# A change to a kernel

A Trainium2 kernel in raw Bass. Each change is traced through the code before it is run; then its result is given, and at the end why.

## The inputs

From the reference program:

~~~python
kernel_name = 'mk_xattn_seq_d1_seqx_r2_51e4e8'
~~~

The reference program's inputs, by name, type and shape:

~~~text
x: float32 [4, 2048, 640]
ctx_768: float32 [4, 154, 384]
L0_xattn_Wq: float32 [640, 640]
L0_xattn_Wk: float32 [384, 640]
L0_xattn_Wv: float32 [384, 640]
L0_xattn_Wq_ca: float32 [4, 640]
L0_xattn_Wk_ca: float32 [384, 640]
L0_xattn_Wv_ca: float32 [384, 640]
L0_xattn_Wout: float32 [640, 640]
L0_xattn_b_out: float32 [640]
~~~

## The kernel

This version passes the check below. Parts that the changes do not touch are left out, as marked.

~~~python
from contextlib import ExitStack
import numpy as np
import concourse.bass as bass
from concourse import mybir
F32 = mybir.dt.float32
F32R = mybir.dt.float32r
ACT = mybir.ActivationFunctionType
ALU = mybir.AluOpType
AX_X = mybir.AxisListType.X
B, S, HID = 4, 2048, 640
HEADS, DH = 8, 80
CAD, TOK, CTX = 384, 4, 154
KEYS = CTX - TOK
SCALE = float(DH) ** -0.5
P = 128
KT = HID // P
CT = CAD // P
CHUNK = 512
CHUNKS = S // CHUNK
ST = CHUNK // P
NST = S // P
VW = DH + 1
REM = KEYS - P
GRP = 4
KR = 120
VT = HEADS * KEYS // KR
VT_HALF = VT // 2
V_HEADS = [sorted({f // KEYS for f in (KR * n, KR * n + KR - 1)}) for n in range(VT_HALF)]
V_ORDER = [0, VT_HALF - 1, 3, 1, 2]
V_SHARED = [n for n in range(VT_HALF) if len(V_HEADS[n]) == 2]
ENC_W = max(KR * n % KEYS for n in range(VT_HALF)) + KR
HT = HEADS * TOK
HALF = HID // 2
BH = B * HT
ROW_OF = np.linspace(0, CAD - 1, S).astype(np.int64)
WIN0 = [int(ROW_OF[CHUNK * i]) for i in range(CHUNKS)]
WIN = max(int(ROW_OF[CHUNK * i + CHUNK - 1]) - WIN0[i] + 1 for i in range(CHUNKS))
TILE_HEADS = [[h for h in range(HEADS) if h * DH < (j + 1) * P and (h + 1) * DH > j * P] for j in range(KT)]
PAIRS = [(j, h) for j in range(KT) for h in TILE_HEADS[j]]
PAIR_AT = {jh: n for n, jh in enumerate(PAIRS)}
BANK_HEADS = [[0, 1, 2], [3, 4, 5], [6, 7]]
def score_runs():
    runs = []
    for bank, heads in enumerate(BANK_HEADS):
        for j in range(KT):
            own = [h for h in TILE_HEADS[j] if h in heads]
            if own:
                runs.append((bank, j, own[0], len(own)))
    return runs
RUNS = score_runs()
SLOTS = S // P
def turns():
    order = []
    for s in range(SLOTS):
        c, t = divmod(s, ST)
        ahead = c + 1 < CHUNKS
        order += [("p", s, 0), ("p", s, 1)]
        if s == 1:
            order.append(("gather", 0))
        if ahead and t == ST - 1:
            order += [("q", c + 1, j) for j in range(KT)]
        if ahead and t == GATHER_AT:
            order.append(("gather", c + 1))
    used, copied, use, bank = [0, 0], [0, 0], {}, 1
    for name in order:
        bank = 1 - bank
        use[name] = (bank, used[bank], copied[bank])
# ... lines 68 to 70 left out
X_AT = [[0, 1], [2], [3, 4], []]
GATHER_AT = 2
T_USE, T_USED, T_COPIED = turns()
T_HIGH = {}
# ... lines 75 to 77 left out
T_HIGHS = len(T_HIGH)
START = 1
GX = CHUNKS * KT
XC_LOADS = 4
XC_AT = [3, 3, 4, 4]
XT_RING = 9
XT_FIRST = 7
XT_STORES = [sum(m % XT_RING == n for m in range(KT, GX)) for n in range(XT_RING)]
XT_NTH = [sum(k % XT_RING == m % XT_RING for k in range(KT, m + 1)) for m in range(GX)]
Q0_MM = 3 * KT
RUNG = 16
DIFF = TOK - 1
YW = HEADS * DIFF
GYW = YW + TOK
SW = GYW + 1
PHASES, GROUPS = 2, 4
UNITS = CHUNKS * CT * GROUPS
M_BANKS = 3
T_BANK = 2
E_BUFS = 2
UNITS_EARLY = 6
def unit_order():
    early, late = [], []
    for q in range(CHUNKS):
        units = [(ct, r) for ct in range(CT) for r in range(GROUPS)]
        early += [(0, q, ct, r) for ct, r in units]
        n = UNITS_EARLY if q + 2 < CHUNKS else 0
        early += [(1, q, ct, r) for ct, r in units[:n]]
        late += [(1, q, ct, r) for ct, r in units[n:]]
    order = []
    for n, (rows, others) in enumerate(ROW_CHOICES):
        order.append(next(u for wanted in (rows, others) for u in late if u[3] in wanted and u not in order))
    return early + order, len(early)
UNITS_STEP = [3, 2, 3, 2, 3, 2, 2, 3, 2, 3, 2, 3, 2, 2, 0, 0]
LOW_ROWS, HIGH_ROWS = (0, 1), (2, 3)
ROW_CHOICES = [((2,), (3,)), ((3,), (2,))]
for _units in UNITS_STEP:
    ROW_CHOICES += [(HIGH_ROWS, LOW_ROWS)] * (_units // 2)
    ROW_CHOICES += [((n,), LOW_ROWS + HIGH_ROWS) for n in range(_units - _units // 2)]
UNIT_ORDER, PHASE0_UNITS = unit_order()
AFTER_TURNED, AFTER_PRODUCTS, AFTER_QUERIES = range(3)
TRIPLES = {8: (AFTER_TURNED, AFTER_QUERIES), 9: (AFTER_PRODUCTS,), 10: (AFTER_TURNED,), 11: (AFTER_TURNED,), 12: (AFTER_TURNED,),
           13: (AFTER_TURNED, AFTER_QUERIES), 14: (AFTER_PRODUCTS,), 15: (AFTER_TURNED,), 16: (AFTER_TURNED,), 17: (AFTER_TURNED,),
           18: (AFTER_TURNED, AFTER_QUERIES), 19: (AFTER_PRODUCTS,), 20: (AFTER_TURNED,)}
UNITS_BEFORE_SPLIT = 12
Y_SHARED = (0,)
Q0_FILL = [0] * 6 + [3, 0, 4, 3, 2, 1, 2, 4, 4, 2, 2, 3, 4, 4, 1]
Q0_ENDS = (6, 12, 17)
Q0_SPLIT, Q0_TURNED, Q0_TRIPLE = 9, 3, 5
UNREAD = 4
UNREAD_SUMS, UNREAD_SETUP = 3, 4
ALL_RUNS = range(7)
RUNS_IN = {(0, 14): ((0, 0),), (0, 15): ((0, 1),), (1, 0): ((0, 2),), (1, 1): ((0, 3),), (1, 2): ((0, 4),), (1, 3): ((0, 5), (0, 6)),
           (1, 10): ((1, 0),), (1, 11): ((1, 1), (1, 2)), (1, 12): ((1, 3), (1, 4)), (1, 13): ((1, 5),), (1, 14): ((1, 6),)}
TURN_CA1, TURN_Z0, FIRST_EXP = 14, 8, 6
def xt_slot(m):
    return (m + XT_FIRST) % XT_RING
def turned_pieces():
    order = []
    for m in range(GX):
        order.append(("x", m))
        if m > KT and m % KT == 2:
            order.append(("g", m // KT - 1))
    return order + [("g", CHUNKS - 1)]
PIECES = turned_pieces()
E_W = GROUPS * CAD
MOVED_BANK = M_BANKS - 1
MOVED = PHASE0_UNITS // M_BANKS
def constants():
    ident = np.eye(P, dtype=np.float32)
    head_of = np.zeros((P, KT, HEADS), np.float32)
    for j in range(KT):
        for p in range(P):
            head_of[p, j, (j * P + p) // DH] = 1
    block_of = np.zeros((1, 1), np.float32)
    pick = np.zeros((CHUNKS, WIN, CHUNK), np.float32)
    for s in range(S):
        pick[s // CHUNK, ROW_OF[s] - WIN0[s // CHUNK], s % CHUNK] = 1
    rem_of = np.zeros((KR, len(V_SHARED), 2), np.float32)
# ... lines 157 to 165 left out
    def __init__(self, eng, sem, rounds, per_round):
        self.eng, self.sem, self.base, self.per_round, self.n = eng, sem, rounds * per_round, per_round, 0
    def done(self, instruction):
        instruction.then_inc(self.sem, 1)
        self.n += 1
        self.eng.wait_ge(self.sem, self.base + self.n)
    def close(self):
        assert self.n == self.per_round, (self.n, self.per_round)
def cross_attention(nc, x, ctx, Wq, Wk, Wv, Wq_ca, Wk_ca, Wv_ca, Wout, b_out,
                    c_ident, c_head_of, c_block_of, c_pick, c_rem_of, c_last_row, c_hi_lo, c_spread, out):
    with ExitStack() as stack:
        def sb(name, shape, dt=F32):
            return stack.enter_context(nc.sbuf_tensor(name, shape, dt))
        def sem(name):
            return stack.enter_context(nc.semaphore(name))
        ident = sb("ident", [P, P])
        head_of = sb("head_of", [P, KT, HEADS])
        rem_of = sb("rem_of", [KR, len(V_SHARED), 2])
        hi_lo = sb("hi_lo", [P, 2])
# ... lines 185 to 187 left out
        vw2_all = nc.dram_tensor("vw2_all", (3, B * HT, HID), F32, kind="Internal").ap()
        gyw_b = sb("gyw_b", [P, len(PAIRS), GYW])
        gyw_all = nc.dram_tensor("gyw_all", (B, P, len(PAIRS) * GYW), F32, kind="Internal").ap()
        xc = sb("xc", [P, 2 * ST, HID])
        xt_h, xt_l = sb("xt_h", [P, KT, CHUNK], F32R), sb("xt_l", [P, KT, CHUNK], F32R)
        xt_raw = xt_l[:, :, :].bitcast(F32)
        xt_all = nc.dram_tensor("xt_all", (B * CHUNKS, P, KT * CHUNK), F32, kind="Internal").ap()
        y_all = sb("y_all", [P, NST, HEADS, SW + 3])
        y_flat = y_all[:, :, :, :].rearrange("p s h n -> p (s h n)")
        wk = y_flat[:, 0:CT * HID].rearrange("p (k n) -> p k n", k=CT)
        wv = y_flat[:, CT * HID:2 * CT * HID].rearrange("p (k n) -> p k n", k=CT)
# ... lines 199 to 202 left out
        ca_mat = sb("ca_mat", [P, PHASES, CAD], F32R)
        gst = sb("gst", [P, ST, HEADS, RUNG])
        unit_max = sb("unit_max", [P, PHASES, CT * GROUPS, CHUNKS])
        row_max = sb("row_max", [P, CT, GROUPS])
        ssum = sb("ssum", [P, CAD])
        z_rec = sb("z_rec", [WIN, CHUNKS * GROUPS])
        z_norm = sb("z_norm", [WIN, CHUNKS * GROUPS, YW])
        s2_diff = sb("s2_diff", [WIN, 2, CHUNKS, YW])
        s2 = sb("s2", [WIN, CHUNKS, HT])
        s2_max = sb("s2_max", [WIN, CHUNKS * HEADS])
        p2 = sb("p2", [WIN, CHUNKS, HT])
        p2_parts = sb("p2_parts", [WIN, CHUNKS, 3, HT], F32R)
        pick = sb("pick", [WIN, CHUNK], F32R)
        pick_all = nc.dram_tensor("pick_all", (CHUNKS, WIN, CHUNK), F32, kind="Internal").ap()
# ... lines 217 to 219 left out
        qt_h, qt_l = sb("qt_h", [P, KT, CHUNK], F32R), sb("qt_l", [P, KT, CHUNK], F32R)
        neg_max = sb("neg_max", [P, 2, HEADS])
        o_rec = sb("o_rec", [P, HEADS])
        ot = sb("ot", [P, 2, 2, HID], F32R)
        moved_maxima = sb("moved_maxima", [P, CHUNK])
# ... lines 225 to 235 left out
        assert E_BUFS * E_W <= at
        probs = work[:, at:at + HEADS * KEYS]
        assert at + HEADS * KEYS <= XT_RING * CHUNK
        e_buf = [work[:, n * E_W:(n + 1) * E_W].rearrange("p (j c) -> p j c", j=GROUPS) for n in range(E_BUFS)]
        xt = work[:, 0:XT_RING * CHUNK].rearrange("p (k s) -> p k s", k=XT_RING)
# ... lines 241 to 246 left out
        raw_flat = xc[:, KT:, :].rearrange("p t n -> p (t n)")
        gyw_raw = raw_flat[:, 0:B * len(PAIRS) * GYW].rearrange("p (b n k) -> p b n k", b=B, n=len(PAIRS))
        m2_at = B * len(PAIRS) * GYW
        m2_diff = raw_flat[:, m2_at:m2_at + KT * B * YW].rearrange("p (j b n) -> p j b n", j=KT, b=B)
        m2_full_sb = o_norm
        k2_bd = probs_t[:, 0:KT, :]
# ... lines 253 to 260 left out
        ps_t = stack.enter_context(nc.psum_tensor("ps_t", [P, 2, 512], F32))
        ps_s = stack.enter_context(nc.psum_tensor("ps_s", [P, 3, 512], F32))
        ps_w = stack.enter_context(nc.psum_tensor("ps_w", [P, 3, 512], F32))
        ps_t_flat = ps_t[:, :, :].rearrange("p a b -> p (a b)")
        ps_s_flat = ps_s[:, :, :].rearrange("p a b -> p (a b)")
        ps_w_flat = ps_w[:, :, :].rearrange("p a b -> p (a b)")
        su_small_in, su_misc_in, su_ca_in, su_wq_in, su_wout_in = (
            sem("su_small_in"), sem("su_misc_in"), sem("su_ca_in"), sem("su_wq_in"), sem("su_wout_in"))
# ... lines 269 to 276 left out
        dve_setup, dve_ca, dve_split, dve_max, dve_z, dve_p2, dve_tile = (
            sem("dve_setup"), sem("dve_ca"), sem("dve_split"), sem("dve_max"), sem("dve_z"), sem("dve_p2"),
            sem("dve_tile"))
# ... lines 280 to 287 left out
        xt_in, xt_high, xt_ready = sem("xt_in"), sem("xt_high"), sem("xt_ready")
        gx_turned, xt_copied, gx_used, g_split, gt_full, g_ready = (
            sem("gx_turned"), sem("xt_copied"), sem("gx_used"), sem("g_split"), sem("gt_full"),
            sem("g_ready"))
        y_copied = [sem("y_copied0"), sem("y_copied1")]
        max_full, max_free, max_moved, cst_max, ca_full, ca_ready = (
            sem("max_full"), sem("max_free"), sem("max_moved"), sem("cst_max"), sem("ca_full"), sem("ca_ready"))
# ... lines 295 to 308 left out
        stored = [sem("stored0"), sem("stored1")]
        x_rows = x.rearrange("b (c t p) n -> (b c) p t n", t=ST, p=P)
        out_rows = out.rearrange("b (n p) h -> (b n) p h", p=P)
        KV_LOADS = 5
        block = stack.enter_context(nc.Block())
        def bank_of(use):
            return T_USE[use][0]
        def filled(b, use):
            return b * T_USED[T_USE[use][0]] + T_USE[use][1] + 1
        def before(b, use):
            return START + b * T_COPIED[T_USE[use][0]] + T_USE[use][2]
        def copied(b, use):
            return before(b, use) + 1
        piece_bank = {piece: ps_t[:, n % 2, :] for n, piece in enumerate(PIECES)}
        vw2_banks = [ps_w[:, 2, 0:HALF], ps_t[:, 0, 0:HALF]]
        score_banks = [ps_w[:, 0:2, 0:CAD], ps_t[:, 0:2, 0:CAD]]
        q0_banks = [ps_w[:, 2, :], ps_w[:, 2, :], ps_w[:, 2, :], ps_w[:, 0, :], ps_w[:, 2, :]]
        sums = ps_w[:, 2, 0:CAD]
# ... lines 327 to 331 left out
        def gy(bank):
            return ps_w[:, bank, 0:2 * HEADS * GYW].rearrange("p (t h n) -> p t h n", t=2, h=HEADS)
        def v_psum(n):
            wide = 2 * len(V_HEADS[n]) * DH
            bank = {1: ps_w[:, 0, :], 2: ps_w[:, 1, :], 3: ps_s[:, 2, :]}.get(n, ps_t[:, 1, :])
            at = 2 * DH if n == VT_HALF - 1 else 0
            return bank[0:KR, at:at + wide].rearrange("p (r n) -> p r n", r=2)
        def unit(u):
            return (*UNIT_ORDER[u], ps_s[:, u % M_BANKS, :])
        @block.sync
        def _(sp):
# ... lines 343 to 349 left out
            for b in range(B):
                def load_x(i, k):
                    sp.dma_start(xc[:, k * ST:(k + 1) * ST, :],
                                 x_rows[bass.ds(b * CHUNKS + i, 1)].rearrange("a p t n -> p (a t) n")).then_inc(xc_in[k], 16)
# ... lines 354 to 382 left out
                for i in range(CHUNKS):
                    if i:
                        for kt in range(KT):
                            m = i * KT + kt
                            sp.wait_ge(xt_copied, b * GX + m + 1)
                            sp.dma_start(xt_all[bass.ds(b * CHUNKS + i, 1), :, kt * CHUNK:(kt + 1) * CHUNK].rearrange(
                                "a p n -> p (a n)"), xt[:, xt_slot(m), :]).then_inc(xt_stored[m % XT_RING], 16)
                    sp.wait_ge(gx_turned, b * GX + (i + 1) * KT)
                    load_x((i + 2) % CHUNKS, i % 2)
                def load_xt(c):
                    sp.dma_start(xt_raw.rearrange("p k s -> p (k s)"),
                                 xt_all[bass.ds(b * CHUNKS + c, 1)].rearrange("a p n -> p (a n)")).then_inc(xt_in, 16)
                def load_pick(c):
                    use = ("gather", c - 1)
                    sp.wait_ge(t_full[bank_of(use)], filled(b, use))
                    sp.dma_start(pick[:, :].bitcast(F32), pick_all[c]).then_inc(pick_in, 16)
# ... lines 399 to 403 left out
                for c in range(1, CHUNKS):
# ... lines 405 to 414 left out
                    if c > 1:
                        sp.wait_ge(y_ready, START + b * SLOTS + (c - 1) * ST)
                        load_x(c, c % 2)
                    if c == 1:
                        load_pick(c)
        @block.tensor
        def _(pe):
            def mm(out, lhs, rhs, start, stop):
                return nc.tensor.matmul(out, lhs, rhs, start=start, stop=stop, skip_group_check=True)
            def mm3(out, lhs_h, lhs_l, rhs_h, rhs_l, start, stop):
                mm(out, lhs_h, rhs_h, start, False)
                mm(out, lhs_h, rhs_l, False, False)
                return mm(out, lhs_l, rhs_h, False, stop)
            def turned(out, in_):
                k = in_.shape[0]
                return nc.tensor.transpose(out, in_, ident[0:k, 0:k])
            def turn_wq(dst, j):
                for k in range(KT):
                    last = turned(dst[:, k * P:(k + 1) * P], stage_w[:, k, j * P:(j + 1) * P])
                last.then_inc(wq_turned, 1)
# ... lines 435 to 467 left out
            def turn_x(k, kt, bank, full):
                for t in range(ST):
                    last = turned(bank[:, t * P:(t + 1) * P], xc[:, k * ST + t, kt * P:(kt + 1) * P])
                last.then_inc(full, 1)
            def turn_ctx(b):
                pe.wait_ge(kv_in, 16 * KV_LOADS * (b + 1))
                for c in range(CT):
                    turned(ps_s[:, 2, c * KEYS:c * KEYS + P], ctx_in[:, 0, c * P:(c + 1) * P])
                    turned(ps_s[:, 2, c * KEYS + P:(c + 1) * KEYS], ctx_in[0:REM, 1, c * P:(c + 1) * P])
                for c in range(CT):
                    last = turned(ps_t[:, 1, c * TOK:(c + 1) * TOK], ca_rows4[:, c * P:(c + 1) * P])
                last.then_inc(enc_full, 1)
# ... lines 480 to 484 left out
            for b in range(B):
# ... lines 486 to 517 left out
                def products(i, kt):
                    pe.wait_ge(xt_copied, b * GX + i * KT + kt + 1)
                    if kt == 0 and i == 0:
                        pe.wait_ge(vals_ready, VT_HALF * (b + 1))
# ... lines 522 to 525 left out
                    if kt == 0 and i:
                        for bank in range(2):
                            pe.wait_ge(y_copied[bank], b * CHUNKS + i)
                    h0, hs, n0 = TILE_HEADS[kt][0], len(TILE_HEADS[kt]), PAIR_AT[(kt, TILE_HEADS[kt][0])]
                    for t in range(ST):
                        at = t % 2 * HEADS * GYW + h0 * GYW
                        last = mm(ps_w[:, t // 2, at:at + hs * GYW], xt[:, xt_slot(i * KT + kt), t * P:(t + 1) * P],
                                  gyw_b[:, n0:n0 + hs, :].rearrange("p n k -> p (n k)"), kt == 0 and t % 2 == 0, kt == KT - 1)
                    last.then_inc(gx_used, 1)
                def piece_free(piece):
                    n = PIECES.index(piece)
                    if n >= 2:
                        kind, old = PIECES[n - 2]
                        if kind == "x":
                            pe.wait_ge(xt_copied, b * GX + old + 1)
                        else:
                            pe.wait_ge(g_ready, b * CHUNKS + old + 1)
                def turn_g(i):
                    pe.wait_ge(g_split, b * CHUNKS + i + 1)
                    piece_free(("g", i))
                    for t in range(ST):
                        last = turned(piece_bank[("g", i)][:, t * P:(t + 1) * P], gst[:, t, :, :].rearrange("p h k -> p (h k)"))
                    last.then_inc(gt_full, 1)
                def max_unit(u):
                    phase, q, ct, r, bank = unit(u)
                    if M_BANKS <= u < PHASE0_UNITS + M_BANKS and u % M_BANKS == MOVED_BANK:
                        pe.wait_ge(max_moved, b * MOVED + u // M_BANKS)
                    elif u >= M_BANKS:
                        pe.wait_ge(max_free, b * PHASES * UNITS + u - M_BANKS + 1)
                    else:
                        pe.wait_ge(keys_ready, b + 1)
# ... lines 557 to 561 left out
                    mm(bank, ca_mat[rows, phase, ct * P:(ct + 1) * P], g[rows, q * CHUNK:(q + 1) * CHUNK], True,
                       True).then_inc(max_full, 1)
                def max_units(first, n):
                    for u in range(first, first + n):
                        max_unit(u)
                def queries0(n, count):
                    for n in range(n, min(n + count, KT * Q0_MM)):
                        j, r = divmod(n, Q0_MM)
                        kt, part = divmod(r, 3)
                        if r == 0 and j == 3:
                            pe.wait_ge(y_copied[0], CHUNKS * (b + 1))
                        elif r == 0 and j:
                            pe.wait_ge(q0_free, b * KT + min(j, 3))
# ... lines 575 to 591 left out
                    def triple(place):
                        nonlocal first
                        if place in TRIPLES.get(m, ()):
                            max_units(first, M_BANKS)
                            first += M_BANKS
# ... lines 597 to 619 left out
                def turn_ca(a):
                    pe.wait_ge(cst_max, b * PHASES + a + 1)
                    for c in range(CT):
                        last = turned(ps_s[:, T_BANK, c * P:(c + 1) * P], cst[:, c, a, :])
                    last.then_inc(ca_full, 1)
# ... lines 625 to 652 left out
                def turn_z(a):
                    pe.wait_ge(ssum_ready, b * PHASES + a + 1)
                    if a == 0:
                        pe.wait_ge(e0_done, 2 * b + 1)
                    if a:
                        pe.wait_ge(w_ready, (b + 1) * PHASES * NST * 2)
                    for w in range(CHUNKS):
                        last = turned(z_banks[a][:, w * P:(w + 1) * P], ssum[:, WIN0[w]:WIN0[w] + WIN])
                    last.then_inc(z_full, 1)
                tile0, chunk0 = b * SLOTS, b * CHUNKS
                def queries(c):
                    for j in range(KT):
                        use = ("q", c, j)
                        pe.wait_ge(t_free[bank_of(use)], before(b, use))
                        cols = slice(j * P, (j + 1) * P)
                        for kt in range(KT):
                            if j == 0:
                                pe.wait_ge(xt_ready, (chunk0 + c) * KT + kt + 1)
                            last = mm3(ps_t[:, bank_of(use), :], wq_h[:, kt, cols], wq_l[:, kt, cols], xt_h[:, kt, :],
                                       xt_l[:, kt, :], kt == 0, kt == KT - 1)
                        last.then_inc(t_full[bank_of(use)], 1)
                def gather(c):
                    use = ("gather", c)
                    pe.wait_ge(pick_in, 16 * (chunk0 + c + 1))
                    pe.wait_ge(p2_ready, b + 1)
                    pe.wait_ge(t_free[bank_of(use)], before(b, use))
                    mm(ps_t[0:3 * HT, bank_of(use), :], p2_parts[:, c, :, :].rearrange("p r n -> p (r n)"), pick[:, :], True,
                       True).then_inc(t_full[bank_of(use)], 1)
                def tile_scores(s, runs=ALL_RUNS):
# ... lines 682 to 684 left out
                    for n in runs:
# ... lines 686 to 689 left out
                        elif s == 0 and first:
                            pe.wait_ge(ca_ready, (b + 1) * PHASES)
                        elif s == 1 and first and bank == 0:
                            pe.wait_ge(z_done, PHASES * b + 1)
                        elif s == 1 and first and bank == 1:
                            pe.wait_ge(e0_done, 2 * b + 2)
                        elif s == 1 and first:
                            pe.wait_ge(p_ready, tile0 + 1)
                        elif s and t == 0:
# ... lines 699 to 702 left out
                        last = mm3(ps_s[:, bank, c0:c0 + hs * KEYS], qt_h[:, j, rows], qt_l[:, j, rows],
                                   keys_h[:, at:at + hs, :].rearrange("p h k -> p (h k)"),
                                   keys_l[:, at:at + hs, :].rearrange("p h k -> p (h k)"), first, True)
                    if runs[-1] == ALL_RUNS[-1]:
                        last.then_inc(s_full, 1)
# ... lines 708 to 741 left out
                def turn_o(s):
                    pe.wait_ge(on_ready, tile0 + s + 1)
                    if s:
                        pe.wait_ge(ya_ready, START + tile0 + s)
                    else:
                        pe.wait_ge(z_done, PHASES * (b + 1))
                    for j in range(KT):
                        last = turned(ot_psum[:, j * P:(j + 1) * P], o_norm[:, j * P:(j + 1) * P])
                    last.then_inc(o_full, 1)
                def project(s, half, kts=range(KT)):
                    c, t = divmod(s, ST)
                    if kts[0] == 0 and half == 0:
                        pe.wait_ge(ot_low, tile0 + s + 1)
# ... lines 755 to 763 left out
                    if kts[-1] == KT - 1:
                        if half == 0 and t == 0:
                            pe.wait_ge(t_free[bank_of(("gather", c))], copied(b, ("gather", c)))
                        mm(out_banks[half], p2_rows[:, c % 2, t * P:(t + 1) * P], vw2_b[:, cols], False,
                           True).then_inc(y_full, 1)
                queries0(done, 2 * Q0_TRIPLE)
                turn_ca(0)
                queries0(done + 2 * Q0_TRIPLE, KT * Q0_MM)
                max_units(PHASE0_UNITS, 2)
                scores(0, 0)
                for n in range(UNREAD):
                    mm(ps_s[:, T_BANK, :], wq_h[:, n, 0:P], xt_h[:, n, :], True, True)
                first = PHASE0_UNITS + 2
                for st in range(NST):
                    a_next, st_next = divmod(st + 1, NST)
                    ahead = UNITS_STEP[st] // 2
                    max_units(first, ahead)
                    scores(a_next, st_next, (0,))
                    max_units(first + ahead, UNITS_STEP[st] - ahead)
                    first += UNITS_STEP[st]
                    scores(a_next, st_next, (1,))
                    weigh(0, st)
# ... lines 786 to 789 left out
                for st in range(NST):
                    if st + 1 < NST:
                        scores(1, st + 1)
                    else:
                        turn_weights(0)
                    weigh(1, st)
                    if st == TURN_Z0:
                        turn_z(0)
                    for s, n in RUNS_IN.get((1, st), ()):
                        tile_scores(s, (n,))
                assert first == PHASES * UNITS
                pe.wait_ge(vw2_in, 16 * 3 * (b + 1))
                pe.wait_ge(wo_ready, 1)
                for s in range(SLOTS):
                    c, t = divmod(s, ST)
                    ahead = c + 1 < CHUNKS
                    if s:
                        turn_weights(s)
                    if ahead and t == ST - 1:
                        queries(c + 1)
                    if s == 1:
# ... lines 811 to 825 left out
                    elif s < SLOTS - 2:
# ... lines 827 to 829 left out
                        turn_o(s)
                    else:
                        if s < SLOTS - 1:
                            project(s - 1, 0)
# ... lines 834 to 841 left out
        def _(act):
# ... lines 843 to 854 left out
            def take_ctx(b):
                act.wait_ge(enc_full, b + 1)
                enc_psum = ps_s[:, 2, 0:CT * KEYS].rearrange("p (c k) -> p c k", c=CT)
                nc.scalar.activation(enc_t[:, :, 0:KEYS], enc_psum, copy).then_inc(enc_ready, 1)
                nc.scalar.activation(enc_t[:, :, KEYS:ENC_W], enc_psum[:, :, 0:ENC_W - KEYS], copy).then_inc(enc_ready, 1)
            take_ctx(0)
            act.wait_ge(su_wout_in, 16)
            nc.scalar.activation(wo_h[:, :, :], stage_w, copy).then_inc(wo_high, 1)
            act.dma_start(pick_all, c_pick).then_inc(pick_out, 16)
            for b in range(B):
                for a in range(PHASES):
                    act.wait_ge(ca_base_full, b * PHASES + a + 1)
                    nc.scalar.activation(ca_mat[:, a, :], ps_w[:, a, 0:CAD], copy).then_inc(ca_base_ready, 1)
                def take_values(m):
                    n = V_ORDER[m]
                    act.wait_ge(v_full, VT_HALF * b + max(m + 1, 2))
                    for i in range(len(V_HEADS[n])):
                        last = nc.scalar.activation(v_all[:, :, n, i, 0:DH], v_psum(n)[:, :, i * DH:(i + 1) * DH], copy,
                                                    scale=rem_of[:, V_SHARED.index(n), i:i + 1] if n in V_SHARED else 1.0)
                    last.then_inc(vals_ready, 1)
                def copy_x(m):
                    i, kt = divmod(m, KT)
                    act.wait_ge(gx_turned, b * GX + m + 1)
                    if m >= XT_RING:
                        old = m - XT_RING
                        act.wait_ge(gx_used, b * GX + old + 1)
                        if old < KT:
                            act.wait_ge(xt_ready, b * CHUNKS * KT + old + 1)
                        else:
                            act.wait_ge(xt_stored[old % XT_RING], 16 * (b * XT_STORES[old % XT_RING] + XT_NTH[old]))
                    nc.scalar.activation(xt[:, xt_slot(m), :], piece_bank[("x", m)], copy).then_inc(xt_copied, 1)
                for m in range(VT_HALF - 1):
                    take_values(m)
                copy_x(0)
                take_values(VT_HALF - 1)
                def copy_y(i):
                    act.wait_ge(gx_used, b * GX + (i + 1) * KT)
                    for bank in range(1 if i in Y_SHARED else 2):
                        st = i * ST + 2 * bank
                        nc.scalar.activation(y_all[:, st:st + 2, :, 0:GYW], gy(bank), copy).then_inc(y_copied[bank], 1)
                def copy_g(i):
                    act.wait_ge(gt_full, b * CHUNKS + i + 1)
                    nc.scalar.activation(g[:, i * CHUNK:(i + 1) * CHUNK], piece_bank[("g", i)], copy).then_inc(g_ready, 1)
                def q0_highs(j):
                    act.wait_ge(q0_full, b * KT + j + 1)
                    nc.scalar.activation(qt_h[:, j, :], q0_banks[j], copy).then_inc(q0_high, 1)
                def move_maximum(t):
                    u = t * M_BANKS + MOVED_BANK
                    act.wait_ge(max_full, b * PHASES * UNITS + u + 1)
                    if t >= 2:
                        act.wait_ge(max_free, b * PHASES * UNITS + u - 2 * M_BANKS + 1)
                    nc.scalar.activation(moved[t % 2], unit(u)[-1], copy).then_inc(max_moved, 1)
                triples = 0
                def move_maxima(m, place):
                    nonlocal triples
                    if place in TRIPLES.get(m, ()):
                        move_maximum(triples)
                        triples += 1
                for k in range(2):
                    act.wait_ge(stored[k], START + 16 * b * (SLOTS // 2))
                for m in range(GX):
                    i, kt = divmod(m, KT)
                    if m:
                        copy_x(m)
                    if 1 <= m <= KT:
                        act.wait_ge(xt_copied, b * GX + m)
                        nc.scalar.activation(xt_h[:, m - 1, :], xt[:, xt_slot(m - 1), :], copy).then_inc(xt_high, 1)
                    if i > 1 and kt == 2:
                        q0_highs(i - 2)
                    move_maxima(m, AFTER_TURNED)
                    if i and kt == 0:
                        copy_y(i - 1)
                    if b == 0 and m == KT + 2:
                        act.wait_ge(vw2_out, 16 * 3)
                    if i and kt == 2:
                        copy_g(i - 1)
                    move_maxima(m, AFTER_PRODUCTS)
                    move_maxima(m, AFTER_QUERIES)
                move_maxima(GX, AFTER_TURNED)
                copy_y(CHUNKS - 1)
                q0_highs(2)
                copy_g(CHUNKS - 1)
                for t in range(triples, MOVED):
                    if t == MOVED - 2:
                        q0_highs(3)
                    move_maximum(t)
                q0_highs(4)
                for n in range(XT_RING):
                    act.wait_ge(xt_stored[n], 16 * XT_STORES[n] * (b + 1))
                act.wait_ge(xt_ready, (b * CHUNKS + 1) * KT)
                tile0 = b * SLOTS
                def high(dst, use):
                    act.wait_ge(t_full[bank_of(use)], filled(b, use))
                    nc.scalar.activation(dst, ps_t[:, bank_of(use), :], copy).then_inc(t_high, 1)
                def x_high(c, kt):
                    act.wait_ge(xt_in, 16 * (b * (CHUNKS - 1) + c))
                    nc.scalar.activation(xt_h[:, kt, :], xt_raw[:, kt, :], copy).then_inc(xt_high, 1)
                def turned_weights(dst, src, use):
                    act.wait_ge(t_full[bank_of(use)], filled(b, use))
                    nc.scalar.activation(dst, src, copy).then_inc(t_free[bank_of(use)], 1)
                def remaining_weights(s):
                    act.wait_ge(t2_full, tile0 + s + 1)
                    nc.scalar.activation(probs_t[0:KR, 2 * GRP:VT, :], t2_bank.rearrange("p (r s) -> p r s", s=P),
                                         copy).then_inc(t2_free, 1)
                def weight(s, h):
                    bank, c = h // 3, h % 3
                    return nc.scalar.activation(probs[:, h * KEYS:(h + 1) * KEYS], ps_s[:, bank, c * KEYS:(c + 1) * KEYS], exp,
                                                bias=neg_max[:, s % 2, h:h + 1], scale=SCALE)
                def weights(s):
                    act.wait_ge(nmax_ready, tile0 + s + 1)
                    for h in range(HEADS):
                        last = weight(s, h)
                    last.then_inc(p_ready, 1)
                def take_output(s):
                    act.wait_ge(o_full, tile0 + s + 1)
                    nc.scalar.activation(ot_h[:, s % 2, :], ot_psum, copy).then_inc(ot_high, 1)
                def store(s):
                    act.wait_ge(y_ready, START + tile0 + s + 1)
                    act.dma_start(out_rows[bass.ds(tile0 + s, 1)].rearrange("a p n -> p (a n)"),
                                  o_tile[:, s % 2, :]).then_inc(stored[s % 2], 16)
                for a in range(PHASES):
                    for st in range(NST):
# ... lines 977 to 986 left out
                        h = st - FIRST_EXP
                        if a and 0 <= h < HEADS:
                            if h == 0:
                                act.wait_ge(nmax_ready, tile0 + 1)
                            last = weight(0, h)
                            if h == HEADS - 1:
                                last.then_inc(p_ready, 1)
                            elif h == BANK_HEADS[h // 3][-1]:
                                last.then_inc(e0_done, 1)
                def queries_next(s):
                    return s % ST == ST - 1 and s // ST + 1 < CHUNKS
                for s in range(SLOTS):
                    c, t = divmod(s, ST)
                    use = ("p", s, 0)
                    turned_weights(probs_t[0:KR, 0:GRP, :], ps_t[0:KR, bank_of(use), :].rearrange("p (r s) -> p r s", r=GRP), use)
# ... lines 1002 to 1029 left out
        def _(pool):
            for b in range(B):
                pool.wait_ge(v_full, VT_HALF * (b + 1))
                nc.gpsimd.memset(y_all[:, :, :, GYW:SW], 1.0).then_inc(y_ones, 1)
                nc.gpsimd.memset(y_all[:, :, :, SW:SW + 3], 0.0).then_inc(y_ones, 1)
        @block.vector
        def _(dve):
# ... lines 1037 to 1045 left out
            v.memset(cst[:, :, :, :], 0.0)
            v.memset(gst[:, :, :, 3 * TOK + 2:RUNG], 0.0)
            steps.done(v.memset(gst[:, :, :, 3 * TOK:3 * TOK + 2], 1.0))
            dve.wait_ge(su_turned, 1)
            n = CT * B * TOK
# ... lines 1051 to 1061 left out
            dve.wait_ge(kv2_full, 1)
            v.tensor_copy(kv2_rows[0:64, :], ps_w[0:64, 2, 0:CAD])
            v.tensor_copy(kv2_rows[64:P, 0:HID - CAD], ps_w[64:P, 2, 0:HID - CAD]).then_inc(kv2_copied, 1)
            dve.wait_ge(su_wq_in, 16)
            steps.done(v.tensor_copy(wq_h[:, :, :], stage_w))
            dve.wait_ge(kv2_turned, 1)
            for a, (dst, full) in enumerate(((k2_bd, kv2_ready), (v2_bd, v2_ready))):
                for j in range(KT):
                    at = j % CT * P + 32 * (a + 2 * (j // CT))
                    mask = head_of[:, j, :].unsqueeze(1).unsqueeze(3).broadcast_to([P, B, HEADS, TOK])
                    src = ps_s[:, 2, at:at + B * TOK].rearrange("p (b t) -> p b t", b=B).unsqueeze(2).broadcast_to([P, B, HEADS, TOK])
                    last = v.tensor_tensor(dst[:, j, :].rearrange("p (b h t) -> p b h t", b=B, h=HEADS), src, mask, ALU.mult)
                last.then_inc(full, 1)
            v.tensor_tensor(wq_l[:, :, :], stage_w, wq_h[:, :, :], ALU.subtract).then_inc(wq_ready, 1)
# ... lines 1076 to 1089 left out
            for j in range(KT):
                n0, h0, hs = PAIR_AT[(j, TILE_HEADS[j][0])], TILE_HEADS[j][0], len(TILE_HEADS[j])
                for lo, hi, src in ((0, YW, m2_diff[:, j, :, :].unsqueeze(2)),
                                    (YW, GYW, wqca_t[:, j, :].unsqueeze(1).unsqueeze(1))):
                    shape = [P, B, hs, hi - lo]
                    last = v.tensor_tensor(gyw_raw[:, :, n0:n0 + hs, lo:hi], src.broadcast_to(shape),
# ... lines 1096 to 1113 left out
            base_columns(0)
            dve.wait_ge(wo_high, 1)
            v.tensor_tensor(wo_l[:, :, :], stage_w, wo_h[:, :, :], ALU.subtract).then_inc(wo_ready, 1)
            dve.wait_ge(vw2_full, 1)
            for half in range(2):
                cols = slice(half * HALF, (half + 1) * HALF)
                steps.done(v.tensor_copy(vw2_h[:, cols], vw2_banks[half]))
                last = v.tensor_tensor(vw2_l[:, cols], vw2_banks[half], vw2_h[:, cols], ALU.subtract)
            last.then_inc(vw2_ready, 1)
            for b in range(B):
                if b:
                    base_columns(b)
                dve.wait_ge(k_full, b + 1)
                def k_psum(j):
                    return ps_s[:, j // 3, j % 3 * KEYS:(j % 3 + 1) * KEYS]
                for m in range(len(PAIRS) + 1):
                    if m < len(PAIRS):
                        j, h = PAIRS[m]
                        v.tensor_scalar(keys_h[:, m, :], k_psum(j), head_of[:, j, h:h + 1], None, ALU.mult).then_inc(keys_high, 1)
                    if m:
                        j, h = PAIRS[m - 1]
                        dve.wait_ge(keys_high, b * len(PAIRS) + m)
                        last = v.scalar_tensor_tensor(keys_l[:, m - 1, :], k_psum(j), head_of[:, j, h:h + 1],
                                                      keys_h[:, m - 1, :], ALU.mult, ALU.subtract)
                last.then_inc(keys_ready, 1)
                splits = Steps(dve, dve_split, b, CHUNKS)
                def split_g(i):
                    if i in Y_SHARED:
                        dve.wait_ge(gx_used, b * GX + (i + 1) * KT)
                        v.tensor_copy(y_all[:, i * ST + 2:(i + 1) * ST, :, 0:GYW], gy(1)).then_inc(y_copied[1], 1)
                    for bank in range(2):
                        dve.wait_ge(y_copied[bank], b * CHUNKS + i + 1)
                    if i:
                        dve.wait_ge(gt_full, b * CHUNKS + i)
                    st = i * ST
                    raw = y_all[:, st:st + ST, :, YW:GYW]
                    v.tensor_copy(gst[:, :, :, TOK:2 * TOK].bitcast(F32R), raw)
                    splits.done(v.tensor_copy(gst[:, :, :, 0:TOK].bitcast(F32R), raw))
                    v.tensor_tensor(gst[:, :, :, 2 * TOK:3 * TOK].bitcast(F32R), raw, gst[:, :, :, 0:TOK],
                                    ALU.subtract).then_inc(g_split, 1)
                def unit_maxima(first, n):
                    for u in range(first, first + n):
                        a, q, ct, r, bank = unit(u)
                        if u < PHASE0_UNITS and u % M_BANKS == MOVED_BANK:
                            dve.wait_ge(max_moved, b * MOVED + u // M_BANKS + 1)
                            bank = moved[u // M_BANKS % 2]
                        else:
                            dve.wait_ge(max_full, b * PHASES * UNITS + u + 1)
                        n = ct * GROUPS + r
                        v.tensor_reduce(unit_max[:, a, n, q:q + 1], bank, AX_X, ALU.max).then_inc(max_free, 1)
                maxima = Steps(dve, dve_max, b, 2 * PHASES)
                def place_maxima(a):
                    dve.wait_ge(max_free, b * PHASES * UNITS + (PHASE0_UNITS, PHASES * UNITS)[a])
                    maxima.done(v.tensor_reduce(row_max[:, :, :].rearrange("p c r -> p (c r)"), unit_max[:, a, :, :], AX_X, ALU.max))
                    at = RUNG * a + 3 * TOK
                    high, low = by_rung[:, :, a, :, at], by_rung[:, :, a, :, at + 1]
                    maxima.done(v.tensor_scalar(high.bitcast(F32R), row_max[:, :, :], -1.0, None, ALU.mult))
                    v.scalar_tensor_tensor(low.bitcast(F32R), row_max[:, :, :], -1.0, high, ALU.mult, ALU.subtract).then_inc(cst_max, 1)
                def take_ca(a):
                    dve.wait_ge(ca_full, b * PHASES + a + 1)
                    v.tensor_copy(ca_mat[:, a, :], ps_s[:, T_BANK, 0:CAD]).then_inc(ca_ready, 1)
                def q0_lows(j):
                    dve.wait_ge(q0_high, b * KT + j + 1)
                    v.tensor_tensor(qt_l[:, j, :], q0_banks[j], qt_h[:, j, :], ALU.subtract).then_inc(q0_free, 1)
                per_chunk = CT * GROUPS
                for kt in range(KT):
                    dve.wait_ge(xt_high, b * CHUNKS * KT + kt + 1)
                    v.tensor_tensor(xt_l[:, kt, :], xt[:, xt_slot(kt), :], xt_h[:, kt, :], ALU.subtract).then_inc(xt_ready, 1)
                split_g(0)
                first = 0
                for i in range(1, CHUNKS):
                    chunk = per_chunk + (UNITS_EARLY if i < CHUNKS - 1 else 0)
                    unit_maxima(first, UNITS_BEFORE_SPLIT)
                    split_g(i)
                    if i < CHUNKS - 1:
                        unit_maxima(first + UNITS_BEFORE_SPLIT, chunk - UNITS_BEFORE_SPLIT)
                        q0_lows(i - 1)
                    first += chunk
                splits.close()
                q0_lows(2)
                unit_maxima(first, per_chunk)
                place_maxima(0)
                q0_lows(3)
                take_ca(0)
                q0_lows(4)
                unit_maxima(PHASE0_UNITS, PHASES * UNITS - PHASE0_UNITS)
                place_maxima(1)
                take_ca(1)
                maxima.close()
                tile0 = b * SLOTS
                steps = Steps(dve, dve_tile, b, 3 * SLOTS)
                def maximum(s):
                    dve.wait_ge(s_full, tile0 + s + 1)
                    v.tensor_reduce(neg_max[:, s % 2, 0:6].rearrange("p (a h) -> p a h", a=2),
                                    ps_s[:, 0:2, 0:3 * KEYS].rearrange("p a (h k) -> p a h k", h=3), AX_X, ALU.max)
                    steps.done(v.tensor_reduce(neg_max[:, s % 2, 6:8], ps_s[:, 2, 0:2 * KEYS].rearrange("p (h k) -> p h k", h=2),
                                               AX_X, ALU.max))
                    v.tensor_scalar(neg_max[:, s % 2, :], neg_max[:, s % 2, :], -SCALE, None, ALU.mult).then_inc(nmax_ready, 1)
                maximum(0)
                zs = Steps(dve, dve_z, b, 4)
                def head_means(a):
                    dve.wait_ge(z_full, b * PHASES + a + 1)
                    z = z_banks[a].rearrange("p (n k) -> p n k", k=32)
                    zs.done(v.reciprocal(z_rec[:, :], z[:, :, GYW]))
                    v.tensor_tensor(z_norm[:, :, :], z[:, :, 0:YW],
                                    z_rec[:, :].unsqueeze(2).broadcast_to([WIN, CHUNKS * GROUPS, YW]), ALU.mult).then_inc(z_done, 1)
                    dve.wait_ge(z_done, b * PHASES + a + 1)
                    zs.done(v.tensor_reduce(s2_diff[:, a, :, :], z_norm[:, :, :].rearrange("p (w j) k -> p w k j", j=GROUPS),
                                            AX_X, ALU.add))
                head_means(0)
                def low(dst, high_part, use):
                    dve.wait_ge(t_high, b * T_HIGHS + T_HIGH[use] + 1)
                    v.tensor_tensor(dst, ps_t[:, bank_of(use), :], high_part, ALU.subtract).then_inc(t_free[bank_of(use)], 1)
                def x_low(c, kt):
                    dve.wait_ge(xt_high, (b * CHUNKS + c) * KT + kt + 1)
                    v.tensor_tensor(xt_l[:, kt, :], xt_raw[:, kt, :], xt_h[:, kt, :], ALU.subtract).then_inc(xt_ready, 1)
                def picked(c):
                    use = ("gather", c)
                    dve.wait_ge(t_full[bank_of(use)], filled(b, use))
                    v.tensor_copy(p2_rows[0:3 * HT, c % 2, :],
                                  ps_t[0:3 * HT, bank_of(use), :]).then_inc(t_free[bank_of(use)], 1)
                def turned_weights(s):
                    use = ("p", s, 1)
                    dve.wait_ge(t_full[bank_of(use)], filled(b, use))
                    v.tensor_copy(probs_t[0:KR, GRP:2 * GRP, :],
                                  ps_t[0:KR, bank_of(use), :].rearrange("p (r s) -> p r s", r=GRP)).then_inc(t_free[bank_of(use)], 1)
                def normalise(s):
                    for r in range(2):
                        dve.wait_ge(ov_full, (tile0 + s) * 2 + r + 1)
                        o = o_banks[r].rearrange("p (q v) -> p q v", q=GRP)
                        steps.done(v.reciprocal(o_rec[:, r * GRP:(r + 1) * GRP], o[:, :, DH]))
                        last = v.tensor_tensor(o_norm[:, r * HALF:(r + 1) * HALF].rearrange("p (q d) -> p q d", q=GRP),
                                               o[:, :, 0:DH],
                                               o_rec[:, r * GRP:(r + 1) * GRP].unsqueeze(2).broadcast_to([P, GRP, DH]), ALU.mult)
                        last.then_inc((on_first, on_ready)[r], 1)
                def output_low(s):
                    dve.wait_ge(ot_high, tile0 + s + 1)
                    v.tensor_tensor(ot_l[:, s % 2, :], ot_psum, ot_h[:, s % 2, :], ALU.subtract).then_inc(ot_low, 1)
                def add_rows(s, half):
                    c, t = divmod(s, ST)
                    if half == 0:
                        dve.wait_ge(stored[s % 2], START + 16 * (b * (SLOTS // 2) + s // 2))
                        if t == 0:
                            dve.wait_ge(xc_in[c % 2], 16 * (b * XC_LOADS + XC_AT[c]))
                    dve.wait_ge(y_full, (tile0 + s) * 2 + half + 1)
                    cols = slice(half * HALF, (half + 1) * HALF)
                    v.tensor_tensor(o_tile[:, s % 2, cols], out_banks[half], xc[:, c % 2 * ST + t, cols],
                                    ALU.add).then_inc((ya_ready, y_ready)[half], 1)
                maximum(1)
                turned_weights(0)
                shares = Steps(dve, dve_p2, b, 7)
                by_head = lambda a: a[:, :, :].rearrange("p w (h t) -> p (w h) t", t=TOK)
                spread_t = s2_max[:, :].unsqueeze(2).broadcast_to([WIN, CHUNKS * HEADS, TOK])
                diffs = s2_diff[:, 0, :, :].rearrange("p w (h t) -> p (w h) t", t=DIFF)
                def queries_next(s):
                    return s % ST == ST - 1 and s // ST + 1 < CHUNKS
                for s in range(SLOTS):
                    c, t = divmod(s, ST)
                    if s:
                        turned_weights(s)
# ... lines 1274 to 1303 left out
                    if c + 1 < CHUNKS and s:
                        for kt in X_AT[0] + X_AT[1] if s == 1 else X_AT[t]:
                            x_low(c + 1, kt)
                    if s > 1:
# ... lines 1308 to 1317 left out
_INS = ["x", "ctx_768", "L0_xattn_Wq", "L0_xattn_Wk", "L0_xattn_Wv", "L0_xattn_Wq_ca", "L0_xattn_Wk_ca",
        "L0_xattn_Wv_ca", "L0_xattn_Wout", "L0_xattn_b_out"]
_CONSTS = ["ident", "head_of", "block_of", "pick", "rem_of", "last_row", "hi_lo", "spread"]
def kernel(**inputs):
# ... lines 1322 to 1326 left out
    for name, a in [(n, inputs[n]) for n in _INS] + [(n, consts[n]) for n in _CONSTS]:
        a = np.ascontiguousarray(a)
        arrays[f"in_{name}_dram"] = a
        args.append(nc.dram_tensor(f"in_{name}_dram", a.shape, mybir.dt.from_np(a.dtype), kind="ExternalInput").ap())
    out = nc.dram_tensor("out_dram", (B, S, HID), F32, kind="ExternalOutput").ap()
# ... lines 1332 to 1335 left out
~~~

## The check

Each version is built for the chip and then run in the instruction-level simulator with its race detector on. The run must end, and the outputs must be finite and agree with the reference within bounds. A version can fail by a data race, a semaphore race, a deadlock, NaN or inf, wrong values, a read of memory that it has not written, or a refusal by the build. The simulator fills memory that was never written with NaN and refuses most reads of bytes that still belong to an earlier tile.

## Change 1, to the kernel above

~~~diff
--- before.py
+++ after.py
@@ -120,10 +120,11 @@
            13: (AFTER_TURNED, AFTER_QUERIES), 14: (AFTER_PRODUCTS,), 15: (AFTER_TURNED,), 16: (AFTER_TURNED,), 17: (AFTER_TURNED,),
            18: (AFTER_TURNED, AFTER_QUERIES), 19: (AFTER_PRODUCTS,), 20: (AFTER_TURNED,)}
 UNITS_BEFORE_SPLIT = 12
+UNITS_AFTER_LAST_SPLIT = 1
 Y_SHARED = (0,)
 Q0_FILL = [0] * 6 + [3, 0, 4, 3, 2, 1, 2, 4, 4, 2, 2, 3, 4, 4, 1]
 Q0_ENDS = (6, 12, 17)
-Q0_SPLIT, Q0_TURNED, Q0_TRIPLE = 9, 3, 5
+Q0_SPLIT, Q0_TURNED, Q0_TRIPLE = 6, 4, 5
 UNREAD = 4
 UNREAD_SUMS, UNREAD_SETUP = 3, 4
 ALL_RUNS = range(7)
@@ -932,10 +933,10 @@
                     move_maxima(m, AFTER_QUERIES)
                 move_maxima(GX, AFTER_TURNED)
                 copy_y(CHUNKS - 1)
+                copy_g(CHUNKS - 1)
                 q0_highs(2)
-                copy_g(CHUNKS - 1)
                 for t in range(triples, MOVED):
-                    if t == MOVED - 2:
+                    if t == MOVED - 1:
                         q0_highs(3)
                     move_maximum(t)
                 q0_highs(4)
@@ -1141,15 +1142,20 @@
                     if i in Y_SHARED:
                         dve.wait_ge(gx_used, b * GX + (i + 1) * KT)
                         v.tensor_copy(y_all[:, i * ST + 2:(i + 1) * ST, :, 0:GYW], gy(1)).then_inc(y_copied[1], 1)
-                    for bank in range(2):
-                        dve.wait_ge(y_copied[bank], b * CHUNKS + i + 1)
                     if i:
                         dve.wait_ge(gt_full, b * CHUNKS + i)
-                    st = i * ST
-                    raw = y_all[:, st:st + ST, :, YW:GYW]
-                    v.tensor_copy(gst[:, :, :, TOK:2 * TOK].bitcast(F32R), raw)
-                    splits.done(v.tensor_copy(gst[:, :, :, 0:TOK].bitcast(F32R), raw))
-                    v.tensor_tensor(gst[:, :, :, 2 * TOK:3 * TOK].bitcast(F32R), raw, gst[:, :, :, 0:TOK],
+                    if i < CHUNKS - 1:
+                        for bank in range(2):
+                            dve.wait_ge(y_copied[bank], b * CHUNKS + i + 1)
+                        st = i * ST
+                        raw = y_all[:, st:st + ST, :, YW:GYW].rearrange("p (a t) h k -> p a (t h) k", a=2)
+                    else:
+                        dve.wait_ge(gx_used, b * GX + (i + 1) * KT)
+                        raw = ps_w[:, 0:2, 0:2 * HEADS * GYW].rearrange("p a (q k) -> p a q k", k=GYW)[:, :, :, YW:GYW]
+                    parts = gst[:, :, :, :].rearrange("p (a t) h k -> p a (t h) k", a=2)
+                    v.tensor_copy(parts[:, :, :, TOK:2 * TOK].bitcast(F32R), raw)
+                    splits.done(v.tensor_copy(parts[:, :, :, 0:TOK].bitcast(F32R), raw))
+                    v.tensor_tensor(parts[:, :, :, 2 * TOK:3 * TOK].bitcast(F32R), raw, parts[:, :, :, 0:TOK],
                                     ALU.subtract).then_inc(g_split, 1)
                 def unit_maxima(first, n):
                     for u in range(first, first + n):
@@ -1183,8 +1189,10 @@
                 first = 0
                 for i in range(1, CHUNKS):
                     chunk = per_chunk + (UNITS_EARLY if i < CHUNKS - 1 else 0)
-                    unit_maxima(first, UNITS_BEFORE_SPLIT)
+                    behind = 0 if i < CHUNKS - 1 else UNITS_AFTER_LAST_SPLIT
+                    unit_maxima(first, UNITS_BEFORE_SPLIT - behind)
                     split_g(i)
+                    unit_maxima(first + UNITS_BEFORE_SPLIT - behind, behind)
                     if i < CHUNKS - 1:
                         unit_maxima(first + UNITS_BEFORE_SPLIT, chunk - UNITS_BEFORE_SPLIT)
                         q0_lows(i - 1)
~~~

### Trace

1. The hunks, in order.
 - Constants: `UNITS_AFTER_LAST_SPLIT = 1` is new. `Q0_SPLIT, Q0_TURNED` go from 9, 3 to 6, 4, which moves PE query matmuls (ps_w banks 2 and 0) around the last turn of `gst`.
 - ACT: `copy_g(3)` now precedes `q0_highs(2)`, and `q0_highs(3)` moves from t = 18 to t = 19. This touches gt_full, q0_full and max_moved.
 - DVE `split_g`: the y_copied waits stay only for i < 3. For i = 3 it waits on gx_used and reads ps_w banks 0 and 1 directly. `gst` is written through the regrouped view `parts`.
 - DVE loop: for i = 3, 11 units run before the split and 1 after.

2. Unit counts. CT = 3 and GROUPS = 4 give 12 units per chunk. UNITS_EARLY adds 6 for q = 0 and 6 for q = 1, so PHASE0_UNITS is 48 + 12 = 60 and MOVED is 20. At i = 1, first = 0: 12 units, split, an empty call, then 6. At i = 2, first = 18, with the same pattern. At i = 3, first = 36: units 36..46, split, then `unit_maxima(47, 1)`. `first` ends at 48 and the next call takes 48..59. Every unit is reduced once, in order.

3. Can deferring unit 47 stop PE before `turn_g(3)`? TRIPLES holds 6 triples for m = 8..12, 6 for 13..17 and 4 for 18..20, so 16 triples cover units 0..47. Unit 46 waits for 44 maxima. Unit 47 is in the moved bank and waits for max_moved 15. Neither needs the maximum of 47. Move t = 15 waits for 47 - 6 + 1 = 42 maxima, which precede the split. This closes.

4. ACT order. `copy_g(3)` waits gt_full 4, from `turn_g(3)`, which waits g_split 4. The DVE split waits gt_full 3 and gx_used 20; it does not wait for `q0_highs(2)`. `piece_free(("g", 3))` looks two pieces back to x 18, copied before the end of the m loop. Then `q0_highs(2)` waits for query tile 2, n = 30..44, and DVE `q0_lows(2)` follows unit 47. Query j = 4 waits `q0_free` 3, which that subtraction supplies. No cycle appears here.

5. `q0_highs(3)` at t = 19. It needs n = 45..59. PE unit 56 waits for max_moved 18 and unit 59 for 19, both supplied by moves 0..18 ahead of this wait. The first PE unit that needs move 19 is unit 62; the printed `max_units(PHASE0_UNITS, 2)` stops at 61 and comes after all query matmuls. DVE unit 59 waits for move 19, but it holds none of n = 45..59. This closes too.

6. Who overwrites ps_w bank 0 while the last split reads it? Query tile 3 uses `q0_banks[3] = ps_w[:, 0, :]` and waits only for ACT's `y_copied[0]`, which no longer proves that DVE has read the bank. Q0_MM = 15, so tile 3 starts at n = 45. Q0_FILL sums to 3+0+4+3+2+1+2+4+4+2+2+3+4+4+1 = 39. With Q0_SPLIT = 6, the batch before the turn ends at exactly 45. Then `turn_g` executes `pe.wait_ge(g_split, b * CHUNKS + i + 1)`, and that increment sits on the last of the three DVE reads. The old value 9 would have reached n = 47. The calls using Q0_SPLIT and Q0_TURNED are left out (products/queries0 region); their printed names and arithmetic agree with this order, and no printed line contradicts it.

7. Bank 1 and y_all. The old DVE wait on `y_copied[1]` for chunk 3 is gone. ACT issues `copy_y(3)` before `copy_g(3)` in its strict FIFO, so g_ready 4 comes from a later ACT activation. The maxima units for chunk 3 consume g; their waits are partly left out. PE reuse of banks 0 and 1 by scores comes after the query work and phase 0, past g_split for DVE's reads. The y_all rows reach `weigh` with the same ACT copies, whose exponentials and `turn_ca` work are later still. No early reader of y_all is printed.

8. Shapes. TOK = 4, DIFF = 3, YW = 24, GYW = 28, RUNG = 16. `2 * HEADS * GYW` is 448 floats, 1792 bytes of a 2048-byte bank. Splitting it gives [128, 2, 16, 28], and the slice [128, 2, 16, 4]. `gst` is [128, 4, 8, 16]; its t step is 8 × 16, so t and h merge to [128, 2, 16, 16]. y_all has t step 8 × 32 and h step 32, so that merge is also uniform. Index q = t·8 + h matches `gy`, whose layout is (t h n), and the bank is t // 2. The values equal those that ACT copies as fp32.

9. Operand legality. The copies read PSUM fp32 and write SBUF. The final subtract has one PSUM input and one SBUF input, and the Trainium skill's PSUM page allows one PSUM tensor input to VectorE. `parts[..., 0:TOK]` is written by the copy that `splits.done` waits on, one increment per chunk, four in all. The old-turn hazard on gst is still covered by `dve.wait_ge(gt_full, b * CHUNKS + i)`.

10. Do ACT and DVE now read the same bank together? Both wait for gx_used 20. ACT's `copy_y(3)` reads banks 0 and 1, and DVE's split reads both. Nothing orders the two. They are reads of data already complete, so no bytes can change and results stay right by dependency. The Trainium skill's PSUM page says that, on silicon, two engines on one bank and quadrant collide even when both read. That is a real hazard on the chip. Whether the check's race detector counts a pair of reads is not settled by any printed line. In the earlier shared split, ACT takes bank 0 and DVE bank 1, so that passage gives no proof of tolerance.

11. Weighing. Waits, counts, shapes and the write-after-read on bank 0 all hold; the last is closed by the `g_split` wait in `turn_g` together with 39 + 6 = 45. The riskiest new access is DVE's read of `ps_w[:, 0:2, ...]` beside ACT's read: a conflict of banks without a writer. If it is reported, the failure is a data race. Since no write is unordered and the data are stable, the forecast leans to a pass, with that doubt left open.

Verdict before the run: it passes the check (chance of passing: 60 in 100).

### Result

The version failed with a data race.

~~~text
PsumBankConflict: PSUM bank conflict (core 0): Activation READ(ps_w) and the earlier DVE READ(ps_w) both use PSUM bank 5, partitions 0-31, and nothing orders them: the earlier instruction is DVE instruction #150 and engine Activation is only synchronized with DVE instructions through #145.
Prior Instruction I-14488 : DVE TensorCopy out=[dt.float32r@gst_set:[[512, 128], [16, 32], [1, 4]]] in=[dt.float32@ps_w_set+24:[[1536, 128], [512, 2], [28, 16], [1, 4]]]  update:S[dve_split]++1
Current Instruction I-11500 : ACT Activation wait:S[gx_used]>=20 out=[dt.float32@y_all_set+3072:[[4096, 128], [32, 16], [1, 28]]] in=[dt.float32@ps_w_set:[[1536, 128], [1, 448]], 0, 1, 0] func=ActivationFunctionType.Copy  update:S[y_copied0]++1
~~~

## Trying a fix

Step 10 found it: bank 5 is `ps_w` bank 0; ACT I-11500 is `copy_y(3)`, DVE I-14488 the last split's copy. ACT is synchronized through DVE #145, not #150. ACT must wait for `g_split` before `copy_y(CHUNKS - 1)`, so both banks are covered and the split stays early.

~~~diff
--- before.py
+++ after.py
@@ -933,4 +933,5 @@
                     move_maxima(m, AFTER_QUERIES)
                 move_maxima(GX, AFTER_TURNED)
+                act.wait_ge(g_split, (b + 1) * CHUNKS)
                 copy_y(CHUNKS - 1)
                 copy_g(CHUNKS - 1)
~~~

The fourth `g_split` increment follows all three DVE reads, so ACT's copies of both banks come after them, and PE's `y_copied[0]` wait then covers both readers. The new risk is a cycle. DVE needs `gx_used` 20, `gt_full` 3 and units up to 46, whose moves and `g` copies ACT issues before the new wait, so none appears. Left-out waits around the changed query batches could still hide a second fault. Chance of passing: 84 in 100.

The patched version passed the check.

The run confirms that the `g_split` wait orders ACT's last copies of both banks after DVE's three reads; no chip ran the patched version. It cures the fault and keeps DVE's direct read. Given up is the overlap of `copy_y(3)` with the split. No run tested the changed constants or unit counts alone, so neither is proven separately.

## Why change 1 failed

The rule comes from the Trainium skill's PSUM page: two engines on one bank and quadrant must not meet, reads against reads included. If they overlap, a chip raises `PSUM_COLLISION` and readers mostly get wrong data. Before the change, `dve.wait_ge(y_copied[bank], b * CHUNKS + i + 1)` protected these lines, after which DVE read `y_all`, not PSUM.

The trace in hindsight. Step 10 went wrong. It found the exact pair ("Nothing orders the two") and then set it aside: "no bytes can change and results stay right by dependency". That assumed that two reads are harmless. By the rule above, the claim of right results does not hold on a chip.

The removed `y_copied` wait and the identical `gx_used` wait on both engines showed the fault before the run.

Step 11 repeats the error by resting on "no write is unordered", and its claim that the waits all hold is false, since the wait between the two readers was missing. Recounted, these figures hold: 60 early units, 20 moves, 16 triples, 39 + 6 = 45, x 18 as the piece two places before g 3, and 1792 bytes.

To carry over. When a change adds an engine's access to PSUM, for example a direct read in place of an SBUF copy made by another engine, check that a semaphore wait, or a chain of them, orders it against every other engine's accesses to the same bank and quadrant, reads against reads included.
